# A change to a kernel

A Trainium2 kernel in raw Bass. Each change is traced through the code before it is run; then its result is given, and at the end why.

## The inputs

From the reference program:

~~~python
kernel_name = 'mk_xattn_ffn_d1_seqx_r4_f7578e'
_drawn_inputs = setup_inputs
def setup_inputs(seed: int=0):
    np.random.seed(seed)
    _w = jnp.asarray
    def _rec_inputs():
        import jax
        import jax.numpy as jnp
        _rk = jax.random.key(seed)
        x = 7.22e-05 + 1 * jax.random.normal(jax.random.fold_in(_rk, 1), (4, 512, 512), jnp.float32)
        _lenS = 512 - jax.random.randint(jax.random.fold_in(_rk, 7), (4,), 0, max(1, 512 // 4) + 1, jnp.int32)
        _lenS2 = 512 - jax.random.randint(jax.random.fold_in(_rk, 8), (4,), 0, max(1, 512 // 4) + 1, jnp.int32)
        _ctx_2048P = jax.random.normal(jax.random.fold_in(_rk, 11), (4, 16, 512), jnp.float32)
        _ctx_2048c = jax.random.dirichlet(jax.random.fold_in(_rk, 511), 0.3 * jnp.ones((16,), jnp.float32), (4, 512))
        _ctx_2048t = jnp.einsum('bsk,bkd->bsd', _ctx_2048c, _ctx_2048P)
        _ctx_2048t = _ctx_2048t * jax.lax.rsqrt(jnp.mean(jnp.square(_ctx_2048t)) + 1e-12) * 0.953939
        ctx_2048 = 4.13588e-05 + 0.999923 * (_ctx_2048t + 0.3 * jax.random.normal(jax.random.fold_in(_rk, 611), (4, 512, 512), jnp.float32))
        return (x, ctx_2048)
    x, ctx_2048 = _rec_inputs()
    def _L0_xattn_setup():
        import jax, jax.numpy as jnp
        import numpy as np
        N_HEAD = 8
        ALPHA = 5.0
        EPS = 1e-12
        def _l2norm(x, axis):
            n = jnp.sqrt(jnp.sum(x * x, axis=axis, keepdims=True))
            return x / jnp.maximum(n, EPS)
        key = jax.random.key(seed)
        kq, kk, kv = jax.random.split(key, 3)
        B, D, T = (4, 256, 512)
        q = jax.random.normal(kq, (B, D, T), dtype=jnp.float32)
        k = jax.random.normal(kk, (B, D, T), dtype=jnp.float32)
        v = jax.random.normal(kv, (B, D, T), dtype=jnp.float32)
        return {'q': q, 'k': k, 'v': v}
    _L0_xattn_all = _L0_xattn_setup()
    _L0_xattn_in = {k: v for k, v in _L0_xattn_all.items() if k in ()}
    del _L0_xattn_all
    def _L0_ffn_setup():
        import jax, jax.numpy as jnp
        import numpy as np
        B, T, D, E, H = (4, 512, 512, 4, 2048)
        TOPK = 2
        CAPACITY_FACTOR = 1
        key = jax.random.key(seed)
        k0, k1, k2, k3 = jax.random.split(key, 4)
        x = jax.random.normal(k0, (B, T, D), dtype=jnp.float32)
        Wg = jax.random.normal(k1, (D, E), dtype=jnp.float32) * 0.02
        bg = jnp.zeros((E,), dtype=jnp.float32)
        W1 = jax.random.normal(k2, (E, D, H), dtype=jnp.float32) * (1.0 / np.sqrt(D))
        W2 = jax.random.normal(k3, (E, H, D), dtype=jnp.float32) * (1.0 / np.sqrt(H))
        return {'x': x, 'Wg': Wg, 'bg': bg, 'W1': W1, 'W2': W2}
    _L0_ffn_all = _L0_ffn_setup()
    _L0_ffn_in = {k: v for k, v in _L0_ffn_all.items() if k in ('Wg', 'bg', 'W1', 'W2')}
    del _L0_ffn_all
    return {'x': x, 'ctx_2048': ctx_2048, 'L0_ffn_Wg': _L0_ffn_in['Wg'], 'L0_ffn_bg': _L0_ffn_in['bg'], 'L0_ffn_W1': _L0_ffn_in['W1'], 'L0_ffn_W2': _L0_ffn_in['W2']}
def setup_inputs(seed=0):
    import zlib
    import numpy as np
    out = dict(_drawn_inputs(seed))
    spreads = {'L0_ffn_bg': (0.0, 0.1)}
    factors = {}
    for name, (base, spread) in spreads.items():
        noise = np.random.default_rng([zlib.crc32(name.encode()), seed]).standard_normal(out[name].shape)
        drawn = base * np.exp(spread * noise) if base else spread * noise
        out[name] = jnp.asarray(drawn.astype(out[name].dtype))
    for name, factor in factors.items():
        out[name] = (out[name] * factor).astype(out[name].dtype)
    return out
~~~

## The kernel

This version passes the check below. Parts that the changes do not touch are left out, as marked.

~~~python
from contextlib import ExitStack
import concourse.bass as bass
from concourse import mybir
F32 = mybir.dt.float32
F32R = mybir.dt.float32r
BF16 = mybir.dt.bfloat16
I32 = mybir.dt.int32
U32 = mybir.dt.uint32
ALU = mybir.AluOpType
ACT = mybir.ActivationFunctionType
AX_X = mybir.AxisListType.X
P = 128
B, S, D = 4, 512, 512
HEADS = 8
DH = S // HEADS
ALPHA = 5.0
NORM_EPS2 = 1e-24
LN_EPS = 1e-5
N_TOK = B * S
UNITS = N_TOK // P
TT = D // P
E, H = 4, 2048
CAP = N_TOK // E
ST = CAP // P
KD = D // P
MT = H // P
CHUNK_M = 2
CHUNKS = MT // CHUNK_M
RAW_BUFS, SPLIT_BUFS = 2, 4
AHEAD = 2
XT_AT = 8
CW = CHUNK_M * P
HALF = KD * CW
KEY_LO, KEY_RANGE, WAYS, ROUNDS = -17.0, 34.0, 32, 6
KEY_CLAMP = 16.64
KEY_OUT = -128.0
NO_SLOT = 4096.0
PAY = 3
NO_TOKEN = 2.0 * N_TOK
EARLY = UNITS - 2
NARROW = 64
REP = NARROW // 2
C_IDENT, C_BEFORE, C_ONES, C_BLOCK, C_IOTA = (P * n for n in range(5))
C_KVEC = 5 * P
C_PICK = C_KVEC + 1
C_TOK = C_PICK + E
C_TIE = C_TOK + UNITS
C_OFFD = C_TIE + E * E
C_RESET = C_OFFD + E * E
C_ALL = C_RESET + E * 2 * UNITS
# ... lines 51 to 67 left out
def xattn_moe_kernel(nc, x, ctx_in, Wg, bg, W1, W2, consts, out):
    x_rows = x.rearrange("b s d -> (b s) d")
    c_rows = ctx_in.rearrange("b s d -> (b s) d")
    out_rows = out.rearrange("b s d -> (b s) d")
    x2n_dram = nc.dram_tensor("x2n_dram", (N_TOK, D), F32, kind="Internal").ap()
    with ExitStack() as stack:
        def sem(name):
            return stack.enter_context(nc.semaphore(name))
        def keep(name, shape, dt=F32):
            return stack.enter_context(nc.sbuf_tensor(name, shape, dt))
# ... lines 78 to 126 left out
        with ExitStack() as phase:
            def att(name, shape, dt=F32):
                return phase.enter_context(nc.sbuf_tensor(name, shape, dt))
            x_all = att("x_all", [P, UNITS, D])
            c_sb = [att(f"c_sb{n}", [P, D]) for n in range(2)]
            c_sq = att("c_sq", [P, D])
            x_norm = att("x_norm", [P, D])
# ... lines 134 to 161 left out
        with ExitStack() as phase:
            def ffn(name, shape, dt=F32):
                return phase.enter_context(nc.sbuf_tensor(name, shape, dt))
# ... lines 165 to 172 left out
        four = stack.enter_context(nc.psum_tensor("four", [P, 4, 512], F32))
        two = [stack.enter_context(nc.psum_tensor(f"two{n}", [P, 512], F32)) for n in range(2)]
        bank_t = stack.enter_context(nc.psum_tensor("bank_t", [P, 512], F32))
        bank_m = stack.enter_context(nc.psum_tensor("bank_m", [P, 512], F32))
# ... lines 177 to 183 left out
        x_in = [sem(f"x_in{n}") for n in range(2)]
        c_in = [sem(f"c_in{n}") for n in range(2)]
        v_ones = sem("v_ones")
        power_set = sem("power_set")
# ... lines 188 to 193 left out
        k_split = sem("k_split")
        xn_done = sem("xn_done")
        csq_done = sem("csq_done")
        xsq_done = sem("xsq_done")
        xt_done = sem("xt_done")
# ... lines 199 to 224 left out
        x2n_done = sem("x2n_done")
        x2t_ready = sem("x2t_ready")
        x2t_taken = sem("x2t_taken")
        logit_ready = sem("logit_ready")
        logit_done = sem("logit_done")
        x2_stored = sem("x2_stored")
        x2n_stored = [sem(f"x2n_stored{n}") for n in range(2)]
# ... lines 232 to 256 left out
        xt_ready = sem("xt_ready")
        xthi_done = sem("xthi_done")
        xt_split = sem("xt_split")
        acc_ready = sem("acc_ready")
        y_done = sem("y_done")
        scattered = sem("scattered")
        block = stack.enter_context(nc.Block())
        def number(u):
            return 2 * u[0] + u[1]
        def after(u):
            return (u[0], 1) if u[1] == 0 else (u[0] + 1, 0)
        def before(u):
            return (u[0], 0) if u[1] == 1 else (u[0] - 1, 1)
        def run_units(engine, unit):
            last = UNITS // 2 - 1
            unit((0, 0), 0, 2)
            unit((0, 1), 1, 2)
            unit((1, 0), 2, 2)
            with engine.Fori(1, last - 1) as h:
                unit((h, 1), 3, 2)
                unit((h + 1, 0), 3, 2)
            unit((last - 1, 1), 3, 2)
            unit((last, 0), 3, 1)
            unit((last, 1), 3, 0)
        def run_experts(engine, expert):
            with engine.Fori(0, E - 1) as e:
                expert(e, False)
            expert(E - 1, True)
        def raw_halves(n):
            return (raw[n][:, 0:HALF].rearrange("p (k c) -> p k c", k=KD),
                    raw[n][:, HALF:2 * HALF].rearrange("p (m d) -> p m d", m=CHUNK_M))
        @block.sync
        def _(sp):
            def load_unit(u):
                n = number(u)
                sp.dma_start(c_sb[u[1]][:, :], c_rows[bass.ds(n * P, P), :]).then_inc(c_in[u[1]], 16)
                sp.dma_start(x_all[:, bass.ds(n, 1), :],
                             x_rows[bass.ds(n * P, P), :].rearrange("p (a d) -> p a d", a=1)
                             ).then_inc(x_in[u[1]], 16)
            def load_chunk(e, c):
                n = c % RAW_BUFS
                up, down = raw_halves(n)
                sp.dma_start(up, W1[bass.ds(e, 1), :, c * CW:(c + 1) * CW]
                             .rearrange("a (k p) c -> p (a k) c", p=P)).then_inc(raw_in[n], 16)
                sp.dma_start(down, W2[bass.ds(e, 1), c * CW:(c + 1) * CW, :]
                             .rearrange("a (m p) d -> p (a m) d", p=P)).then_inc(raw_in[n], 16)
            load_unit((0, 0))
            sp.dma_start(cst[:, :], consts).then_inc(cst_in, 16)
            load_unit((0, 1))
            sp.dma_start(wg_e[:, :, :], Wg.rearrange("(k p) e -> p k e", p=P)).then_inc(wg_in, 16)
            sp.dma_start(bgb[:, :], bg.rearrange("(a e) -> a e", a=1).broadcast_to([P, E])).then_inc(bg_in, 16)
            def store_unit(u):
                n = number(u)
                sp.wait_ge(x2_done, n + 1)
                sp.dma_start(out_rows[bass.ds(n * P, P), :].rearrange("p (a d) -> p a d", a=1),
                             x_all[:, bass.ds(n, 1), :]).then_inc(x2_stored, 16)
                sp.wait_ge(x2n_done, n + 1)
                sp.dma_start(x2n_dram[bass.ds(n * P, P), :], x2n[u[1]][:, :]).then_inc(x2n_stored[u[1]], 16)
            def load_next(u):
                n = number(u)
                sp.wait_ge(k_split, n - 1)
                sp.wait_ge(v_ready, n - 1)
                sp.wait_ge(xn_done, n - 1)
                load_unit(u)
            for c in range(RAW_BUFS):
                load_chunk(0, c)
            load_next((1, 0))
            with sp.Fori(1, UNITS // 2 - 1) as h:
                load_next((h, 1))
                store_unit((h - 1, 0))
                load_next((h + 1, 0))
                store_unit((h - 1, 1))
            end = UNITS // 2 - 1
            load_next((end, 1))
            for u in ((end - 1, 0), (end - 1, 1), (end, 0), (end, 1)):
                store_unit(u)
            def expert(e, last):
                for c in range(CHUNKS):
                    k = c + RAW_BUFS
                    if last and k >= CHUNKS:
                        break
                    sp.wait_ge(wlo_done, e * CHUNKS + c + 1)
                    load_chunk(e if k < CHUNKS else e + 1, k % CHUNKS)
            run_experts(sp, expert)
            sp.wait_ge(x2_stored, 16 * UNITS)
            for n in range(2):
                sp.wait_ge(x2n_stored[n], 16 * UNITS // 2)
            sp.wait_ge(scattered, 16 * ST * E)
        @block.gpsimd
        def _(pool):
            def inv_sqrt(dst, src, n):
                return nc.gpsimd.tensor_tensor(dst, src, power[:, 0:n], ALU.pow)
# ... lines 349 to 351 left out
            pool.wait_ge(power_set, 1)
            def prepare(u):
                pool.wait_ge(var_done, number(u) + 1)
                inv_sqrt(rstd[:, :], var_e[:, :], 1).then_inc(rstd_done, 1)
            def query_norms(u):
                pool.wait_ge(ssq_floor, number(u) + 1)
                inv_sqrt(rnorm[u[1]][:, 1, :, :].rearrange("p t h -> p (t h)"), ss_max[:, 8:16], 8
                         ).then_inc(rq_done, 1)
            def key_norms(u):
                pool.wait_ge(ssk_floor, number(u) + 1)
                inv_sqrt(rnorm[u[1]][:, 0, :, :].rearrange("p t h -> p (t h)"), ss_max[:, 0:8], 8
                         ).then_inc(rk_done, 1)
            def key_remainders(u, behind):
                n = number(u)
                pool.wait_ge(khi_done, n + 1)
                if behind:
                    pool.wait_ge(rstd2_done, n - 1)
                else:
                    pool.wait_ge(rk_done, n + 1)
                for h in range(2):
                    if h == 1:
                        pool.wait_ge(k_half, n + 1)
                    ch = slice(DH * h, DH * (h + 1))
                    nc.gpsimd.tensor_tensor(k_hl[h][u[1]][DH * (1 - h):DH * (2 - h), :], c_sb[u[1]][ch, :],
                                                   k_hl[h][u[1]][ch, :].bitcast(F32), ALU.subtract
                                                   ).then_inc(k_split if h else k_half, 1)
                pool.wait_ge(k_split, n + 1)
            def finish(u):
                n = number(u)
                pool.wait_ge(var2_done, n + 1)
                inv_sqrt(rstd2[:, :], var2_e[:, :], 1).then_inc(rstd2_done, 1)
            prepare((0, 0))
            query_norms((0, 0))
            prepare((0, 1))
            key_norms((0, 0))
            key_remainders((0, 0), False)
            def unit(u, behind, ahead):
                if ahead:
                    query_norms(after(u))
                if ahead > 1:
                    prepare(after(after(u)))
                if ahead:
                    if behind:
                        pool.wait_ge(exp_done, TT * number(u))
                    key_norms(after(u))
                if behind:
                    finish(before(u))
                if ahead:
                    key_remainders(after(u), behind > 0)
            run_units(pool, unit)
            finish((UNITS // 2 - 1, 1))
            for c in range(AHEAD):
                pool.wait_ge(whi_done, c + 1)
                nc.gpsimd.tensor_tensor(w_lo[c][:, :], raw[c][:, :], w_hi[c][:, :].bitcast(F32), ALU.subtract
                                        ).then_inc(wlo_done, 1)
            pool.wait_ge(logit_done, UNITS)
            pool.wait_ge(x2_stored, 16 * UNITS)
            for n in range(2):
                pool.wait_ge(x2n_stored[n], 16 * UNITS // 2)
            nc.gpsimd.memset(x_got[:, :, :], 0.0).then_inc(got_clear, 1)
            nc.gpsimd.memset(o_got[:, :, :], 0.0).then_inc(got_clear, 1)
            pool.wait_ge(got_clear, 2)
            def gather_x(e):
                pool.wait_ge(idx_done, e + 1)
                for t in range(ST):
                    nc.gpsimd.indirect_dma_start(
                        x_got[:, t, :], None, x2n_dram,
                        bass.IndirectOffsetOnAxis(idx_all[:, e, t:t + 1], 0),
                        bounds_check=N_TOK - 1, oob_is_err=False).then_inc(x_gathered[t], 16)
            gather_x(0)
            for e in range(E):
# ... lines 423 to 427 left out
                for t in range(ST):
                    nc.gpsimd.indirect_dma_start(
                        o_got[:, t, :], None, out_rows,
                        bass.IndirectOffsetOnAxis(idx_all[:, e, t:t + 1], 0),
                        bounds_check=N_TOK - 1, oob_is_err=False).then_inc(o_gathered, 16)
                for t in range(ST):
                    pool.wait_ge(y_done, ST * (e + 1) + t + 1)
                    nc.gpsimd.indirect_dma_start(
                        out_rows, bass.IndirectOffsetOnAxis(idx_all[:, e, t:t + 1], 0), o_got[:, t, :], None,
                        bounds_check=N_TOK - 1, oob_is_err=False).then_inc(scattered, 16)
        @block.scalar
        def _(act):
            def square_queries(u, reused):
                n = number(u)
                act.wait_ge(xt_done, n + 1)
                if reused:
                    act.wait_ge(ssq_done, n)
                nc.scalar.activation(x_sq[:, :], bank_m[:, :], ACT.Square).then_inc(xsq_done, 1)
            def take_v(u, behind):
                n = number(u)
                act.wait_ge(v_ready, n + 1)
                if behind > 1:
                    act.wait_ge(pv_done, TT * (n - 1))
                nc.scalar.activation(v_t[u[1]][:, :, 0:4:3, :],
                                     bank_t[:, :].rearrange("p (t h d) -> p t h d", t=TT, h=2),
                                     ACT.Copy).then_inc(v_taken, 1)
                if behind:
                    act.wait_ge(ssk_done, n)
                nc.scalar.activation(c_sq[:, :], bank_t[:, :], ACT.Square).then_inc(csq_done, 1)
            def round_keys(u, reused):
                n = number(u)
                act.wait_ge(c_in[u[1]], 16 * (u[0] + 1))
                if reused:
                    act.wait_ge(scores_ready, TT * (n - 1))
                for h in range(2):
                    ch = slice(DH * h, DH * (h + 1))
                    last = nc.scalar.activation(k_hl[h][u[1]][ch, :], c_sb[u[1]][ch, :], ACT.Copy)
                last.then_inc(khi_done, 1)
            def repeat_queries(u):
                act.wait_ge(q_done, number(u) + 1)
                for h in range(2):
                    last = nc.scalar.activation(q_hh[h][u[1]][DH * (1 - h):DH * (2 - h), :],
                                                q_f[DH * h:DH * (h + 1), :], ACT.Copy)
                last.then_inc(q_twice, 1)
            def exponentials(u, t, reused):
                g = TT * number(u) + t
                act.wait_ge(scores_ready, g + 1)
                if reused:
                    act.wait_ge(pv_done, g - 1)
                for h in range(2):
                    last = nc.scalar.activation(prob[h][t % 2][:, :], s_ps[:, 2 * (t % 2) + h, :], ACT.Exp,
                                                scale=rnorm[u[1]][:, 0, t, h:h + 1])
                last.then_inc(exp_done, 1)
            def take_o(u, reused):
                n = number(u)
                act.wait_ge(pv_done, TT * (n + 1))
                if reused:
                    act.wait_ge(on_done, n)
                nc.scalar.activation(p_sum[0:DH, :], o_ps[0][DH:P, :], ACT.Copy)
                nc.scalar.activation(p_sum[DH:P, :], o_ps[1][0:DH, :], ACT.Copy).then_inc(sum_taken, 1)
                nc.scalar.activation(o_sb[0:DH, :], o_ps[0][0:DH, :], ACT.Copy)
                nc.scalar.activation(o_sb[DH:P, :], o_ps[1][DH:P, :], ACT.Copy).then_inc(o_taken, 1)
            def take_x2t(u):
                act.wait_ge(x2t_ready, number(u) + 1)
                nc.scalar.activation(x2n_t[:, :, :], bank_t[:, :].rearrange("p (k t) -> p k t", k=KD),
                                     ACT.Copy).then_inc(x2t_taken, 1)
            round_keys((0, 0), False)
            act.wait_ge(v_ones, 2)
            square_queries((0, 0), False)
            take_v((0, 0), 0)
            repeat_queries((0, 0))
            square_queries((0, 1), True)
            act.wait_ge(rk_done, 1)
            def unit(u, behind, ahead):
                exponentials(u, 0, behind > 0)
                if ahead:
                    take_v(after(u), behind + 1)
                exponentials(u, 1, behind > 0)
                if ahead:
                    round_keys(after(u), behind > 0)
                exponentials(u, 2, True)
                if ahead:
                    repeat_queries(after(u))
                exponentials(u, 3, True)
                if behind:
                    take_x2t(before(u))
                if ahead > 1:
                    square_queries(after(after(u)), True)
                take_o(u, behind > 0)
                if ahead:
                    act.wait_ge(rk_done, number(u) + 2)
            run_units(act, unit)
            def split_hi(e, c):
                act.wait_ge(raw_in[c % RAW_BUFS], 32 * ((CHUNKS // RAW_BUFS) * e + c // RAW_BUFS + 1))
                nc.scalar.activation(w_hi[c % SPLIT_BUFS][:, :], raw[c % RAW_BUFS][:, :], ACT.Copy
                                     ).then_inc(whi_done, 1)
            for c in range(AHEAD):
                split_hi(0, c)
            take_x2t((UNITS // 2 - 1, 1))
            act.wait_ge(margin_done, 2)
            nc.scalar.activation(p_exp[:, :, :], margin[:, :, :], ACT.Exp, scale=-1.0).then_inc(e_neg, 1)
            for t in range(ST):
                act.wait_ge(xt_ready, t + 1)
                nc.scalar.activation(xt_hi[:, 0, :, t * P:(t + 1) * P],
                                     (bank_t, bank_m)[t % 2][:, :].rearrange("p (k t) -> p k t", k=KD),
                                     ACT.Copy).then_inc(xthi_done, 1)
            def expert(e, last):
                for m in range(MT):
                    n = MT * e + m
                    act.wait_ge(z_ready, n + 1)
                    nc.scalar.activation(h_f[m % 2][:, :], z_ps[m % 2][:, :], ACT.Gelu)
                    nc.scalar.activation(h_hi[m % 2][:, :], z_ps[m % 2][:, :], ACT.Gelu).then_inc(gelu_done, 1)
                    if m % CHUNK_M == 0:
                        c = m // CHUNK_M + AHEAD
                        if c < CHUNKS:
                            split_hi(e, c)
                        elif not last:
                            split_hi(e + 1, c - CHUNKS)
            run_experts(act, expert)
        @block.vector
        def _(dve):
            def statistics(u):
                n = number(u)
                dve.wait_ge(x_in[u[1]], 16 * (u[0] + 1))
                nc.vector.bn_stats(stats[:, :], x_all[:, bass.ds(n, 1), :].rearrange("p a d -> p (a d)")
                                   ).then_inc(bn_done, 1)
                dve.wait_ge(bn_done, n + 1)
                nc.vector.memset(pad[:, :], 0.0)
                nc.vector.bn_aggr(mv[:, :], stats[:, :]).then_inc(mv_done, 1)
                dve.wait_ge(mv_done, n + 1)
                nc.vector.tensor_scalar(var_e[:, :], mv[:, 1:2], LN_EPS, None, ALU.add).then_inc(var_done, 1)
            def normalize(u):
                n = number(u)
                dve.wait_ge(rstd_done, n + 1)
                nc.vector.tensor_scalar(x_norm[:, :], x_all[:, bass.ds(n, 1), :].rearrange("p a d -> p (a d)"),
                                        mv[:, 0:1], rstd[:, 0:1], ALU.subtract, ALU.mult).then_inc(xn_done, 1)
            def sum_query_squares(u):
                n = number(u)
                dve.wait_ge(xsq_done, n + 1)
                nc.vector.tensor_reduce(ss[:, 8:16], x_sq[:, :].rearrange("p (g d) -> p g d", d=DH), AX_X,
                                        ALU.add).then_inc(ssq_done, 1)
                dve.wait_ge(ssq_done, n + 1)
                nc.vector.tensor_scalar(ss_max[:, 8:16], ss[:, 8:16], NORM_EPS2, None, ALU.max
                                        ).then_inc(ssq_floor, 1)
            def sum_key_squares(u):
                n = number(u)
                dve.wait_ge(csq_done, n + 1)
                nc.vector.tensor_reduce(ss[:, 0:8], c_sq[:, :].rearrange("p (g d) -> p g d", d=DH), AX_X,
                                        ALU.add).then_inc(ssk_done, 1)
                dve.wait_ge(ssk_done, n + 1)
                nc.vector.tensor_scalar(ss_max[:, 0:8], ss[:, 0:8], NORM_EPS2, None, ALU.max
                                        ).then_inc(ssk_floor, 1)
            def take_logits(u):
                n = number(u)
                dve.wait_ge(logit_ready, n + 1)
                nc.vector.tensor_tensor(logits[:, bass.ds(n, 1), :].rearrange("p a e -> p (a e)"),
                                        bank_t[:, 0:E], bgb[:, :], ALU.add).then_inc(logit_done, 1)
            def queries(u, follow, reused):
                n = number(u)
                dve.wait_ge(rq_ready, n + 1)
                if reused:
                    dve.wait_ge(q_twice, n)
                nc.vector.scalar_tensor_tensor(q_f[:, :], x_norm[:, :], ALPHA, bank_m[:, :], ALU.mult, ALU.mult
                                               ).then_inc(q_done, 1)
                dve.wait_ge(q_done, n + 1)
                for h in range(2):
                    ch = slice(DH * h, DH * (h + 1))
                    last = nc.vector.tensor_copy(q_hh[h][u[1]][ch, :], q_f[ch, :])
                last.then_inc(qhi_done, 1)
                if follow is not None:
                    normalize(follow)
                dve.wait_ge(qhi_done, n + 1)
                for h in range(2):
                    ch = slice(DH * h, DH * (h + 1))
                    last = nc.vector.tensor_tensor(q_lo[u[1]][ch, :], q_f[ch, :],
                                                   q_hh[h][u[1]][ch, :].bitcast(F32), ALU.subtract)
                last.then_inc(q_split, 1)
            def widen_queries(u):
                dve.wait_ge(rq_done, number(u) + 1)
                nc.vector.tensor_copy(wide_q[:, :, :, :], rnorm[u[1]][:, 1, :, :].unsqueeze(3)
                                      .broadcast_to([P, TT, 2, DH])).then_inc(wq_done, 1)
            def invert_sums(u):
                n = number(u)
                dve.wait_ge(sum_taken, n + 1)
                nc.vector.reciprocal(p_inv[:, :], p_sum[:, :]).then_inc(inv_done, 1)
            def residual(u):
                n = number(u)
                xu = x_all[:, bass.ds(n, 1), :].rearrange("p a d -> p (a d)")
                dve.wait_ge(o_taken, n + 1)
                dve.wait_ge(inv_done, n + 1)
                nc.vector.tensor_tensor(o_norm[:, :], o_sb[:, :], p_inv[:, :], ALU.mult).then_inc(on_done, 1)
                dve.wait_ge(on_done, n + 1)
                nc.vector.tensor_tensor(xu, xu, o_norm[:, :], ALU.add).then_inc(x2_done, 1)
                dve.wait_ge(x2_done, n + 1)
                nc.vector.memset(pad[:, :], 0.0)
                nc.vector.bn_stats(stats2[:, :], xu).then_inc(bn2_done, 1)
                dve.wait_ge(bn2_done, n + 1)
                nc.vector.memset(pad2[:, :], 0.0)
                nc.vector.bn_aggr(mv2[:, :], stats2[:, :]).then_inc(mv2_done, 1)
                dve.wait_ge(mv2_done, n + 1)
                nc.vector.tensor_scalar(var2_e[:, :], mv2[:, 1:2], LN_EPS, None, ALU.add).then_inc(var2_done, 1)
            def normalize_x2(u, reused):
                n = number(u)
                xu = x_all[:, bass.ds(n, 1), :].rearrange("p a d -> p (a d)")
                dve.wait_ge(rstd2_done, n + 1)
                if reused:
                    dve.wait_ge(x2n_stored[u[1]], 16 * u[0])
                nc.vector.tensor_scalar(x2n[u[1]][:, :], xu, mv2[:, 0:1], rstd2[:, 0:1], ALU.subtract, ALU.mult
                                        ).then_inc(x2n_done, 1)
            dve.wait_ge(cst_in, 16)
            dve.wait_ge(bg_in, 16)
            dve.wait_ge(wg_in, 16)
            nc.vector.tensor_copy(wg[:, :, :].rearrange("p k (r e) -> p k r e", e=E),
                                  wg_e[:, :, :].unsqueeze(2).broadcast_to([P, KD, NARROW // E, E])
                                  ).then_inc(wg_done, 1)
            nc.vector.tensor_copy(before_b[:, :], cst[:, C_BEFORE:C_BEFORE + P]).then_inc(bf_done, 1)
            nc.vector.tensor_copy(ones_b[:, :], cst[:, C_ONES:C_ONES + P]).then_inc(bf_done, 1)
            nc.vector.tensor_copy(block_b[:, :], cst[:, C_BLOCK:C_BLOCK + P]).then_inc(bf_done, 1)
            statistics((0, 0))
            normalize((0, 0))
            sum_query_squares((0, 0))
            statistics((0, 1))
            widen_queries((0, 0))
            sum_key_squares((0, 0))
            queries((0, 0), (0, 1), False)
            def unit(u, behind, ahead):
                if ahead:
                    sum_query_squares(after(u))
                if ahead > 1:
                    statistics(after(after(u)))
                if behind:
                    invert_sums(before(u))
                if ahead:
                    sum_key_squares(after(u))
                    widen_queries(after(u))
                if behind:
                    residual(before(u))
                    normalize_x2(before(u), behind > 2)
                if ahead:
                    queries(after(u), after(after(u)) if ahead > 1 else None, True)
                if behind and ahead:
                    take_logits(before(u))
            run_units(dve, unit)
            end = (UNITS // 2 - 1, 1)
            done = [0]
            def put(ins):
                done[0] += 1
                ins.then_inc(step, 1)
            def link(ins):
                put(ins)
                dve.wait_ge(step, done[0])
            def keys_of(a, b):
                four_d = [P, b - a, E, E]
                l_j = logits[:, a:b, :].unsqueeze(2).broadcast_to(four_d)
                l_i = logits[:, a:b, :].unsqueeze(3).broadcast_to(four_d)
                tie = cst[:, C_TIE:C_TIE + E * E].rearrange("p (i j) -> p i j", i=E).unsqueeze(1).broadcast_to(four_d)
                offd = cst[:, C_OFFD:C_OFFD + E * E].rearrange("p (i j) -> p i j", i=E).unsqueeze(1).broadcast_to(four_d)
# ... lines 685 to 695 left out
                nc.vector.tensor_tensor(margin[:, a:b, :], logits[:, a:b, :], other[:, a:b, :], ALU.subtract
                                        ).then_inc(margin_done, 1)
                dve.wait_ge(margin_done, 1 if a == 0 else 2)
                link(nc.vector.tensor_scalar(clamped[:, a:b, :], margin[:, a:b, :], KEY_CLAMP, -KEY_CLAMP,
                                             ALU.min, ALU.max))
                link(nc.vector.tensor_tensor(key[:, a:b, :], clamped[:, a:b, :], key_b[:, a:b, :], ALU.add))
                nc.vector.tensor_copy(key_w[:, a:b, :, :], key[:, a:b, :].unsqueeze(3).broadcast_to([P, b - a, E, WAYS])
                                      ).then_inc(key_done, 1)
            dve.wait_ge(logit_done, EARLY)
            keys_of(0, EARLY)
            take_logits(before(end))
            invert_sums(end)
            residual(end)
            normalize_x2(end, True)
            width = KEY_RANGE / WAYS
            put(nc.vector.memset(low[:, :], KEY_LO))
# ... lines 712 to 714 left out
            put(nc.vector.tensor_scalar(junk[:, 0:EARLY * P], four_flat[:, 0:EARLY * P], thr[:, 0:1], None,
                                        ALU.is_ge, ALU.add, accum_out=count0[:, :]))
            take_logits(end)
            dve.wait_ge(logit_done, UNITS)
            keys_of(EARLY, UNITS)
            dve.wait_ge(e_neg, 1)
            link(nc.vector.tensor_scalar(p_exp[:, :, :], p_exp[:, :, :], 1.0, None, ALU.add))
            put(nc.vector.reciprocal(p_sel[:, :, :], p_exp[:, :, :]))
            for r in range(ROUNDS):
                n_keys = count[:, 0:1]
                if r == 0:
# ... lines 726 to 731 left out
                    put(nc.vector.tensor_tensor(p_lo[:, :, :], p_sel[:, :, :], p_hi[:, :, :].bitcast(F32),
                                                ALU.subtract))
                else:
                    link(nc.vector.tensor_scalar(junk[:, :], four_flat, thr[:, 0:1], None,
                                                 ALU.is_ge, ALU.add, accum_out=count[:, :]))
# ... lines 737 to 782 left out
            def one_hot(e, a, b):
                shape = [P, b - a, P]
                nc.vector.tensor_tensor(onehot[e % 2][:, a:b, :],
                                        cst[:, C_IOTA:C_IOTA + P].unsqueeze(1).broadcast_to(shape),
                                        s_lo[:, e, a:b].unsqueeze(2).broadcast_to(shape), ALU.is_equal
                                        ).then_inc(oh_done, 1)
            def payload(a, b):
                shape = [P, b - a, UNITS, ST]
                link(nc.vector.tensor_tensor(sel[:, a:b, :, :], s_hi[:, a:b, :].unsqueeze(3).broadcast_to(shape),
                                             cst[:, C_IOTA:C_IOTA + ST].unsqueeze(1).unsqueeze(1).broadcast_to(shape),
                                             ALU.is_equal))
                tok = cst[:, C_TOK:C_TOK + UNITS].unsqueeze(1).unsqueeze(3).broadcast_to(shape)
                hi, lo = (part[:, :, a:b].bitcast(F32).rearrange("p t e -> p e t").unsqueeze(3).broadcast_to(shape)
                          for part in (p_hi, p_lo))
                for n, what in enumerate((tok, hi, lo)):
                    nc.vector.tensor_tensor(pay[:, a:b, :, :, n], sel[:, a:b, :, :], what, ALU.mult
                                            ).then_inc(pay_done, 1)
            def slots_of(e):
                got = four[:, e, 0:ST * PAY].rearrange("p (s c) -> p s c", c=PAY)
                dve.wait_ge(found_ready, e + 1)
                nc.vector.tensor_scalar(idx_all[:, e, :], got[:, :, 0], NO_TOKEN, None, ALU.add).then_inc(idx_done, 1)
                nc.vector.tensor_reduce(prob_all[:, e, :], got[:, :, 1:PAY], AX_X, ALU.add).then_inc(prob_done, 1)
# ... lines 805 to 815 left out
            def split_lo(e, c):
                n = CHUNKS * e + c
                dve.wait_ge(whi_done, n + 1)
                nc.vector.tensor_tensor(w_lo[c % SPLIT_BUFS][:, :], raw[c % RAW_BUFS][:, :],
                                        w_hi[c % SPLIT_BUFS][:, :].bitcast(F32), ALU.subtract
                                        ).then_inc(wlo_done, 1)
            def split_tokens(e, t, parity):
                g = ST * e + t
                bank = (bank_t, bank_m)[t % 2][:, :].rearrange("p (a k t) -> p a k t", a=1, k=KD)
                hi = xt_hi[:, bass.ds(parity, 1), :, t * P:(t + 1) * P]
                lo = xt_lo[:, bass.ds(parity, 1), :, t * P:(t + 1) * P]
                dve.wait_ge(xt_ready, g + 1)
                nc.vector.tensor_copy(hi, bank).then_inc(xthi_done, 1)
                dve.wait_ge(xthi_done, g + 1)
                nc.vector.tensor_tensor(lo, bank, hi.bitcast(F32), ALU.subtract).then_inc(xt_split, 1)
# ... lines 831 to 838 left out
            def expert(e, last):
                for m in range(MT):
# ... lines 841 to 843 left out
                    if m % CHUNK_M == 0:
# ... lines 845 to 847 left out
                        elif not last:
                            split_lo(e + 1, c - CHUNKS)
                    if not last and XT_AT <= m < XT_AT + ST:
                        split_tokens(e + 1, m - XT_AT, (e + 1) % 2)
                dve.wait_ge(o_gathered, 16 * ST * (e + 1))
                for t in range(ST):
                    dve.wait_ge(acc_ready, ST * e + t + 1)
                    nc.vector.scalar_tensor_tensor(o_got[:, t, :], acc_ps[:, t, :], prob_all[:, bass.ds(e, 1), t],
                                                   o_got[:, t, :], ALU.mult, ALU.add).then_inc(y_done, 1)
            run_experts(dve, expert)
        @block.tensor
        def _(pe):
            def transpose_queries(u):
                pe.wait_ge(xn_done, number(u) + 1)
                for t in range(TT):
                    last = nc.tensor.transpose(bank_m[:, t * P:(t + 1) * P], x_norm[:, t * P:(t + 1) * P], ident)
                last.then_inc(xt_done, 1)
            def values(u):
                pe.wait_ge(c_in[u[1]], 16 * (u[0] + 1))
                for t in range(TT):
                    last = nc.tensor.transpose(bank_t[:, t * P:(t + 1) * P], c_sb[u[1]][:, t * P:(t + 1) * P],
                                               ident)
                last.then_inc(v_ready, 1)
            def spread_queries(u):
                pe.wait_ge(wq_done, number(u) + 1)
                for t in range(TT):
                    last = nc.tensor.transpose(bank_m[:, t * P:(t + 1) * P],
                                               wide_q[:, t, :, :].rearrange("p h d -> p (h d)"), ident)
                last.then_inc(rq_ready, 1)
            def scores(u, t, reused):
                if reused:
                    pe.wait_ge(exp_done, TT * number(u) + t - 1)
                for h in range(2):
                    ch = slice(DH * h, DH * (h + 1))
                    keys = slice(t * P, (t + 1) * P)
                    bank = s_ps[:, 2 * (t % 2) + h, :]
                    nc.tensor.matmul(bank, k_hl[h][u[1]][:, keys], q_hh[h][u[1]][:, :], start=True, stop=False)
                    last = nc.tensor.matmul(bank, k_hl[h][u[1]][ch, keys], q_lo[u[1]][ch, :], start=False, stop=True)
                last.then_inc(scores_ready, 1)
            def weighted_values(u, t):
                pe.wait_ge(exp_done, TT * number(u) + t + 1)
                for h in range(2):
                    last = nc.tensor.matmul(o_ps[h][:, :], v_t[u[1]][:, t, 2 * h:2 * h + 2, :]
                                            .rearrange("p a d -> p (a d)"), prob[h][t % 2][:, :],
                                            start=(t == 0), stop=(t == TT - 1))
                last.then_inc(pv_done, 1)
            def transpose_x2(u):
                pe.wait_ge(x2n_done, number(u) + 1)
                for k in range(KD):
                    last = nc.tensor.transpose(bank_t[:, k * P:(k + 1) * P], x2n[u[1]][:, k * P:(k + 1) * P],
                                               ident)
                last.then_inc(x2t_ready, 1)
            def router_logits(u):
                pe.wait_ge(x2t_taken, number(u) + 1)
                for k in range(KD):
                    last = nc.tensor.matmul(bank_t[:, 0:NARROW], x2n_t[:, k, :], wg[:, k, :],
                                            start=(k == 0), stop=(k == KD - 1))
                last.then_inc(logit_ready, 1)
            pe.wait_ge(cst_in, 16)
            pe.wait_ge(wg_done, 1)
            pe.wait_ge(bf_done, 3)
            transpose_queries((0, 0))
            values((0, 0))
            spread_queries((0, 0))
            pe.wait_ge(q_done, 1)
            transpose_queries((0, 1))
            pe.wait_ge(q_split, 1)
            pe.wait_ge(q_twice, 1)
            pe.wait_ge(k_split, 1)
            scores((0, 0), 0, False)
            def unit(u, behind, ahead):
                n = number(u)
                scores(u, 1, behind > 0)
                if ahead:
                    if behind > 1:
                        pe.wait_ge(logit_done, n - 1)
                    else:
                        pe.wait_ge(csq_done, n + 1)
                    values(after(u))
                if behind:
                    pe.wait_ge(o_taken, n)
                else:
                    pe.wait_ge(v_taken, 1)
                weighted_values(u, 0)
                scores(u, 2, True)
                weighted_values(u, 1)
                if ahead:
                    spread_queries(after(u))
                scores(u, 3, True)
                weighted_values(u, 2)
                if behind:
                    pe.wait_ge(csq_done, n + (2 if ahead else 1))
                    transpose_x2(before(u))
                if ahead > 1:
                    pe.wait_ge(q_done, n + 2)
                    transpose_queries(after(after(u)))
                weighted_values(u, 3)
                if behind:
                    router_logits(before(u))
                if ahead:
                    pe.wait_ge(q_split, n + 2)
                    pe.wait_ge(q_twice, n + 2)
                    pe.wait_ge(k_split, n + 2)
                    scores(after(u), 0, True)
            run_units(pe, unit)
            end = (UNITS // 2 - 1, 1)
            def transpose_keys(a, b, part):
                pe.wait_ge(key_done, part)
                for t in range(a, b):
                    last = nc.tensor.transpose(four[:, t // 4, (t % 4) * P:(t % 4 + 1) * P],
                                               key_w[:, t, :, :].rearrange("p e w -> p (e w)"), ident)
                last.then_inc(key_t, 1)
            pe.wait_ge(exp_done, TT * UNITS)
            transpose_keys(0, EARLY, 1)
            pe.wait_ge(logit_done, UNITS - 1)
            transpose_x2(end)
            router_logits(end)
            transpose_keys(EARLY, UNITS, 2)
            for r in range(ROUNDS):
                pe.wait_ge(enough_done, r + 1)
                nc.tensor.matmul(bank_m[:, 0:1], block_b[:, :], enough[:, :], start=True, stop=True
                                 ).then_inc(n_ready, 1)
            pe.wait_ge(pick_done, 1)
            nc.tensor.matmul(bank_t[:, 0:E], cst[:, C_ONES:C_ONES + P], lowpick[:, :], start=True, stop=True
                             ).then_inc(t_ready, 1)
            pe.wait_ge(mask_done, 1)
            flat = E * 2 * UNITS
            mask_flat = mask[:, :, :, :].rearrange("p e g t -> p (e g t)")
            nc.tensor.matmul(two[0][:, flat:2 * flat], ones_b[:, :], mask_flat, start=True, stop=True)
            nc.tensor.matmul(two[0][:, 0:flat], before_b[:, :], mask_flat, start=True, stop=True
                             ).then_inc(pre_ready, 1)
            def find(e):
                pe.wait_ge(pay_done, PAY if e == 0 else 2 * PAY)
                for t in range(UNITS):
                    if t % (UNITS // 2) == 0:
                        pe.wait_ge(oh_done, 1 + t // (UNITS // 2) if e == 0 else e + 2)
                    last = nc.tensor.matmul(four[:, e, 0:ST * PAY], onehot[e % 2][:, t, :],
                                            pay[:, e, t, :, :].rearrange("p s c -> p (s c)"),
                                            start=(t == 0), stop=(t == UNITS - 1))
                last.then_inc(found_ready, 1)
            def transpose_tokens(t):
                bank = (bank_t, bank_m)[t % 2]
                for k in range(KD):
                    last = nc.tensor.transpose(bank[:, k * P:(k + 1) * P], x_got[:, t, k * P:(k + 1) * P], ident)
                last.then_inc(xt_ready, 1)
            def up(e, m, parity):
                pe.wait_ge(wlo_done, CHUNKS * e + m // CHUNK_M + 1)
                c, z = (m // CHUNK_M) % SPLIT_BUFS, z_ps[m % 2]
                for k in range(KD):
                    w = slice(k * CW + (m % CHUNK_M) * P, k * CW + (m % CHUNK_M + 1) * P)
                    x_h = xt_hi[:, bass.ds(parity, 1), k, :].rearrange("p a t -> p (a t)")
                    x_l = xt_lo[:, bass.ds(parity, 1), k, :].rearrange("p a t -> p (a t)")
                    nc.tensor.matmul(z[:, :], w_hi[c][:, w], x_h, start=(k == 0), stop=False)
                    nc.tensor.matmul(z[:, :], w_hi[c][:, w], x_l, start=False, stop=False)
                    last = nc.tensor.matmul(z[:, :], w_lo[c][:, w], x_h, start=False, stop=(k == KD - 1))
                last.then_inc(z_ready, 1)
# ... lines 1004 to 1030 left out
            def expert(e, last):
                for m in range(MT):
# ... lines 1033 to 1037 left out
                    down(e, m)
                    if not last and XT_AT <= m < XT_AT + ST:
                        pe.wait_ge(x_gathered[m - XT_AT], 16 * (e + 2))
                        pe.wait_ge(xt_split, ST * (e + 1) + m - XT_AT - 1)
                        transpose_tokens(m - XT_AT)
            run_experts(pe, expert)
_INS = ["x", "ctx_2048", "L0_ffn_Wg", "L0_ffn_bg", "L0_ffn_W1", "L0_ffn_W2"]
def kernel(**inputs):
# ... lines 1046 to 1050 left out
    for name, a in [(n, np.ascontiguousarray(inputs[n])) for n in _INS] + [("consts", constants())]:
        arrays[f"in_{name}"] = a
        args.append(nc.dram_tensor(f"in_{name}", a.shape, F32, kind="ExternalInput").ap())
    out = nc.dram_tensor("out_0", (B, S, D), F32, kind="ExternalOutput").ap()
# ... lines 1055 to 1058 left out
~~~

## The check

Each version is built for the chip and then run in the instruction-level simulator with its race detector on. The run must end, and the outputs must be finite and agree with the reference within bounds. A version can fail by a data race, a semaphore race, a deadlock, NaN or inf, wrong values, a read of memory that it has not written, or a refusal by the build. The simulator fills memory that was never written with NaN and refuses most reads of bytes that still belong to an earlier tile. The race detector takes semaphore waits and drains, with what follows from them, as order. Queue order serves between TensorE's matmuls and transposes, except in the row-tile case below; on another engine it does not order a compute instruction's write after an earlier compute instruction's read, whatever the distance. It also counts as data races, when nothing orders them, two engines on one PSUM bank and 32-partition quadrant, reads included; two matmuls from different row tiles of one tiling mode into one bank and quadrant; and two Pool instructions in which different Q7 cores both read or both write the same 16 partitions, the cores being counted from each operand's start partition. A wait on an engine's compute instruction covers its earlier compute instructions. Most reads of SBUF or PSUM bytes last written under another tensor's name are refused, padding included.

## Change 1, to the kernel above

~~~diff
--- before.py
+++ after.py
@@ -269,12 +269,12 @@
             return (u[0], 0) if u[1] == 1 else (u[0] - 1, 1)
         def run_units(engine, unit):
             last = UNITS // 2 - 1
-            unit((0, 0), 0, 2)
-            unit((0, 1), 1, 2)
-            unit((1, 0), 2, 2)
+            unit((0, 0), 0, 3)
+            unit((0, 1), 1, 3)
+            unit((1, 0), 2, 3)
             with engine.Fori(1, last - 1) as h:
-                unit((h, 1), 3, 2)
-                unit((h + 1, 0), 3, 2)
+                unit((h, 1), 3, 3)
+                unit((h + 1, 0), 3, 3)
             unit((last - 1, 1), 3, 2)
             unit((last, 0), 3, 1)
             unit((last, 1), 3, 0)
@@ -287,12 +287,13 @@
                     raw[n][:, HALF:2 * HALF].rearrange("p (m d) -> p m d", m=CHUNK_M))
         @block.sync
         def _(sp):
-            def load_unit(u):
-                n = number(u)
-                sp.dma_start(c_sb[u[1]][:, :], c_rows[bass.ds(n * P, P), :]).then_inc(c_in[u[1]], 16)
+            def load_x(u):
+                n = number(u)
                 sp.dma_start(x_all[:, bass.ds(n, 1), :],
                              x_rows[bass.ds(n * P, P), :].rearrange("p (a d) -> p a d", a=1)
                              ).then_inc(x_in[u[1]], 16)
+            def load_c(u):
+                sp.dma_start(c_sb[u[1]][:, :], c_rows[bass.ds(number(u) * P, P), :]).then_inc(c_in[u[1]], 16)
             def load_chunk(e, c):
                 n = c % RAW_BUFS
                 up, down = raw_halves(n)
@@ -300,10 +301,12 @@
                              .rearrange("a (k p) c -> p (a k) c", p=P)).then_inc(raw_in[n], 16)
                 sp.dma_start(down, W2[bass.ds(e, 1), c * CW:(c + 1) * CW, :]
                              .rearrange("a (m p) d -> p (a m) d", p=P)).then_inc(raw_in[n], 16)
-            load_unit((0, 0))
+            load_x((0, 0))
+            load_c((0, 0))
             sp.dma_start(cst[:, :], consts).then_inc(cst_in, 16)
-            load_unit((0, 1))
             sp.dma_start(wg_e[:, :, :], Wg.rearrange("(k p) e -> p k e", p=P)).then_inc(wg_in, 16)
+            load_x((0, 1))
+            load_c((0, 1))
             sp.dma_start(bgb[:, :], bg.rearrange("(a e) -> a e", a=1).broadcast_to([P, E])).then_inc(bg_in, 16)
             def store_unit(u):
                 n = number(u)
@@ -314,10 +317,11 @@
                 sp.dma_start(x2n_dram[bass.ds(n * P, P), :], x2n[u[1]][:, :]).then_inc(x2n_stored[u[1]], 16)
             def load_next(u):
                 n = number(u)
+                sp.wait_ge(xn_done, n - 1)
+                load_x(u)
                 sp.wait_ge(k_split, n - 1)
                 sp.wait_ge(v_ready, n - 1)
-                sp.wait_ge(xn_done, n - 1)
-                load_unit(u)
+                load_c(u)
             for c in range(RAW_BUFS):
                 load_chunk(0, c)
             load_next((1, 0))
@@ -381,15 +385,13 @@
                 pool.wait_ge(var2_done, n + 1)
                 inv_sqrt(rstd2[:, :], var2_e[:, :], 1).then_inc(rstd2_done, 1)
             prepare((0, 0))
+            prepare((0, 1))
             query_norms((0, 0))
-            prepare((0, 1))
             key_norms((0, 0))
             key_remainders((0, 0), False)
+            prepare((1, 0))
+            query_norms((0, 1))
             def unit(u, behind, ahead):
-                if ahead:
-                    query_norms(after(u))
-                if ahead > 1:
-                    prepare(after(after(u)))
                 if ahead:
                     if behind:
                         pool.wait_ge(exp_done, TT * number(u))
@@ -398,6 +400,10 @@
                     finish(before(u))
                 if ahead:
                     key_remainders(after(u), behind > 0)
+                if ahead > 2:
+                    prepare(after(after(after(u))))
+                if ahead > 1:
+                    query_norms(after(after(u)))
             run_units(pool, unit)
             finish((UNITS // 2 - 1, 1))
             for c in range(AHEAD):
@@ -505,18 +511,19 @@
                 exponentials(u, 1, behind > 0)
                 if ahead:
                     round_keys(after(u), behind > 0)
+                if behind > 1:
+                    take_x2t(before(before(u)))
                 exponentials(u, 2, True)
+                exponentials(u, 3, True)
                 if ahead:
                     repeat_queries(after(u))
-                exponentials(u, 3, True)
-                if behind:
-                    take_x2t(before(u))
                 if ahead > 1:
                     square_queries(after(after(u)), True)
                 take_o(u, behind > 0)
                 if ahead:
                     act.wait_ge(rk_done, number(u) + 2)
             run_units(act, unit)
+            take_x2t((UNITS // 2 - 1, 0))
             def split_hi(e, c):
                 act.wait_ge(raw_in[c % RAW_BUFS], 32 * ((CHUNKS // RAW_BUFS) * e + c // RAW_BUFS + 1))
                 nc.scalar.activation(w_hi[c % SPLIT_BUFS][:, :], raw[c % RAW_BUFS][:, :], ACT.Copy
@@ -645,28 +652,31 @@
             nc.vector.tensor_copy(block_b[:, :], cst[:, C_BLOCK:C_BLOCK + P]).then_inc(bf_done, 1)
             statistics((0, 0))
             normalize((0, 0))
+            statistics((0, 1))
             sum_query_squares((0, 0))
-            statistics((0, 1))
             widen_queries((0, 0))
             sum_key_squares((0, 0))
             queries((0, 0), (0, 1), False)
+            statistics((1, 0))
+            sum_query_squares((0, 1))
             def unit(u, behind, ahead):
-                if ahead:
-                    sum_query_squares(after(u))
-                if ahead > 1:
-                    statistics(after(after(u)))
                 if behind:
                     invert_sums(before(u))
                 if ahead:
+                    widen_queries(after(u))
                     sum_key_squares(after(u))
-                    widen_queries(after(u))
                 if behind:
                     residual(before(u))
-                    normalize_x2(before(u), behind > 2)
                 if ahead:
                     queries(after(u), after(after(u)) if ahead > 1 else None, True)
-                if behind and ahead:
-                    take_logits(before(u))
+                if behind:
+                    normalize_x2(before(u), behind > 2)
+                if behind > 1:
+                    take_logits(before(before(u)))
+                if ahead > 2:
+                    statistics(after(after(after(u))))
+                if ahead > 1:
+                    sum_query_squares(after(after(u)))
             run_units(dve, unit)
             end = (UNITS // 2 - 1, 1)
             done = [0]
@@ -919,8 +929,8 @@
                 n = number(u)
                 scores(u, 1, behind > 0)
                 if ahead:
-                    if behind > 1:
-                        pe.wait_ge(logit_done, n - 1)
+                    if behind > 2:
+                        pe.wait_ge(logit_done, n - 2)
                     else:
                         pe.wait_ge(csq_done, n + 1)
                     values(after(u))
@@ -930,20 +940,20 @@
                     pe.wait_ge(v_taken, 1)
                 weighted_values(u, 0)
                 scores(u, 2, True)
+                if behind > 1:
+                    pe.wait_ge(csq_done, n + (2 if ahead else 1))
+                    transpose_x2(before(before(u)))
                 weighted_values(u, 1)
                 if ahead:
                     spread_queries(after(u))
                 scores(u, 3, True)
+                if behind > 1:
+                    router_logits(before(before(u)))
                 weighted_values(u, 2)
-                if behind:
-                    pe.wait_ge(csq_done, n + (2 if ahead else 1))
-                    transpose_x2(before(u))
                 if ahead > 1:
                     pe.wait_ge(q_done, n + 2)
                     transpose_queries(after(after(u)))
                 weighted_values(u, 3)
-                if behind:
-                    router_logits(before(u))
                 if ahead:
                     pe.wait_ge(q_split, n + 2)
                     pe.wait_ge(q_twice, n + 2)
@@ -957,8 +967,11 @@
                     last = nc.tensor.transpose(four[:, t // 4, (t % 4) * P:(t % 4 + 1) * P],
                                                key_w[:, t, :, :].rearrange("p e w -> p (e w)"), ident)
                 last.then_inc(key_t, 1)
+            pe.wait_ge(logit_done, UNITS - 2)
+            transpose_x2(before(end))
             pe.wait_ge(exp_done, TT * UNITS)
             transpose_keys(0, EARLY, 1)
+            router_logits(before(end))
             pe.wait_ge(logit_done, UNITS - 1)
             transpose_x2(end)
             router_logits(end)
~~~

### Trace

1. The diff, hunk by hunk.
 - `run_units`: `ahead` becomes 3 for units 0 to 12; units 13, 14, 15 keep 2, 1, 0.
 - `load_x`/`load_c`: `load_unit` is split; touches `x_all`, `c_sb`, `x_in`, `c_in`, with `xn_done`, `k_split`, `v_ready` waits. The prologue order of loads changes.
 - Pool: `prepare` runs three units ahead, `query_norms` two, both at the end of the unit (`rstd`, `rnorm[..][:,1]`).
 - Scalar: `take_x2t` lags two units, before exponential 2; `repeat_queries` moves after exponential 3; a tail `take_x2t((7,0))` is added.
 - Vector: `statistics` and `sum_query_squares` move to the end; `normalize_x2` goes after `queries`; `take_logits` lags two units.
 - Tensor: the `logit_done` wait becomes `n - 2`; `transpose_x2` and `router_logits` lag two units (`bank_t`); the tail gains unit 14.

2. Trip counts. UNITS = 16, last = 7. Units 0, 1, 2 run, then h = 1..5 gives 3..12, then 13, 14, 15. `statistics` in the prologue covers 0, 1, 2; units 0..12 cover 3..15. `sum_query_squares` covers 0, 1, then 2..15 from units 0..13. `take_logits` at `behind > 1` covers 0..13 in units 2..15, which fits `logit_done >= EARLY` = 14 before `keys_of(0, EARLY)`. Every count is complete.

3. Loads. Can two loads on one `x_in` be in flight together? `load_x(n)` waits `xn_done >= n - 1`, so unit n-2 was normalized, and its `statistics` had waited for its load. `load_c(n)` waits for `k_split` and `v_ready` of unit n-2, both readers of that `c_sb`; scalar's `khi_done` precedes `k_split`. `x_all` has a slot per unit. These hold.

4. Does the longer lead stall SP? In unit n vector needs x of n+3. SP reaches it after `load_c(n+2)` and `store_unit(n-1)`. The store needs `x2_done` n and `x2n_done` n, both issued in vector's unit n before `statistics(n+3)`. No cycle there.

5. Statistics scratch. `bn_aggr` of n+3 overwrites `mv`, which `normalize(n+2)` read. The load's wait only reaches `xn_done` n+2, one short of that normalize. However `dve.wait_ge(bn_done, n + 1)` inside `statistics` names a later vector instruction and covers the earlier normalize. `var_e` was consumed before `rstd_done`, which that normalize awaited. `rstd` is rewritten only after the new `var_done`, again later than normalize.

6. Query path. `query_norms(n+2)` writes `rnorm[n%2][:,1]` after `ssq_floor`, later on vector than `widen_queries(n)`. `ss_max[:,8:16]` is rewritten after `rq_done` of n+1 was awaited. `wide_q` is rewritten after `queries(n)` awaited `rq_ready`. `bank_m` is handed over by `wq_done` and `q_done`, and `x_norm` by `xsq_done`. The prologue is consistent: `prepare((0,1))` needs only `statistics((0,1))`, now before the sums.

7. Scalar moves. `repeat_queries(n+1)` after exponential 3 blocks nothing that exponential 3 needs; `scores(u, 3)` uses unit n's queries. `take_x2t(n-2)` waits for a transpose that needs `csq_done` n+2, incremented earlier in that scalar unit, and `x2n_done` n-1 from vector's unit n-1. No cycle. `x2n_t` is safe because each new `x2t_ready` follows the previous router matmuls in tensor order.

8. `x2n` slots. `normalize_x2(n-1)` overwrites the data of n-3. Tensor read it in its unit n-1, and vector's `take_logits(n-3)` there waited on `logit_ready`; the store is covered by `x2n_stored`. This is ordered.

9. `bank_t`, middle trip n = 5. `values(6)` waits `logit_done >= 3`, so vector has read logits 0..2. Then `csq_done >= 7` and `transpose_x2(3)`, `x2t_taken`, `router_logits(3)`, and vector's `take_logits(3)`, which unit 6 awaits with `logit_done >= 4`. For n = 2, nothing was in the bank but values, and `csq_done` suffices. Unit 14: `values(15)` waits `logit_done >= 12`, then `router_logits(12)` writes `bank_t[:, 0:64]`.

10. `bank_t`, last trip n = 15. `ahead` is 0, so `pe.wait_ge(logit_done, n - 2)` and `values` are both skipped. Tensor reaches `transpose_x2(13)`, writing all of `bank_t`. What orders this after vector's read in `take_logits(12)`? The transpose's own wait is `x2n_done >= 14`, the increment of `normalize_x2(13)` in vector's unit 14. In the new vector order that instruction precedes `take_logits(before(before(u)))`, which is `take_logits(12)` in that same unit. So it covers nothing of the read.

11. Other waits tensor makes between `router_logits(12)` and that transpose, each tested:
 - `q_split >= 16`, `q_twice >= 16`: `queries(15)` in vector's unit 14, before `normalize_x2(13)`.
 - `k_split >= 16`: Pool's remainders for 15, after `rstd2_done` 14 and so `var2_done` 14, from `residual(13)`, earlier too.
 - `o_taken >= 15`: scalar's `take_o(14)`, whose `on_done` 14 also comes from `residual(13)`.
 - `exp_done` up to 61 for unit 15: scalar waited `rk_done` 16, reached through `ssk_floor` 16, early in vector's unit 14.
 - `csq_done >= 16`: `take_v(15)` waited `ssk_done` 15, from vector's unit 13.
 None follows `take_logits(12)`. In the old order the corresponding wait `x2n_done >= 15` came from vector's unit 15, after `take_logits(13)` of unit 14, so it covered the read.

12. Is the pair a conflict by itself? Vector reads `bank_t[:, 0:4]` on all partitions; tensor writes the same bytes, bank and quadrants. The Trainium skill, on the PSUM buffer, says two engines on one bank and quadrant at once raise a collision, without arbitration.

13. Tail. Tensor waits `logit_done >= 14` before `transpose_x2(14)` and `logit_done >= 15` before `transpose_x2(15)`. `transpose_keys(0, EARLY, 1)` needs `key_done` 1, which vector gives before it wants logits 14. Scalar takes 14, then 15. The tail closes; `keys_of` is partly left out, but its printed part needs only the first 14 logits.

14. Weighing. Counts, loads, scratch buffers and the tail hold. In unit 15 the `logit_done` wait is lost with `ahead`, while the swap of `normalize_x2` and `take_logits` removes the order that had stood in for it. The race detector works on waits, so timing should not hide the pair. The forecast is a data race on `bank_t` between `transpose_x2(13)` and the logits read of unit 12.

Verdict before the run: it fails with a data race (chance of passing: 5 in 100).

### Result

The version failed with a data race.

~~~text
PsumBankConflict: PSUM bank conflict (core 0): PE WRITE(bank_t) and the earlier DVE READ(bank_t) both use PSUM bank 6, partitions 0-31, and nothing orders them: the earlier instruction is DVE instruction #383 and engine PE is only synchronized with DVE instructions through #382.
Prior Instruction I-1671 : DVE TensorTensor wait:S[logit_ready]>=13 out=[dt.float32@logits_set+48:[[64, 128], [1, 4]]] in=[dt.float32@bank_t_set:[[512, 128], [1, 4]], dt.float32@bgb_set:[[4, 128], [1, 4]]] op=AluOpType.add  update:S[logit_done]++1
Current Instruction I-2690 :  PE Matmult wait:S[x2n_done]>=14 out=[dt.float32@bank_t_set:[[512, 128], [1, 128]]] in=[dt.float32@cst_set:[[821, 128], [1, 128]], dt.float32@x2n1_set:[[512, 128], [1, 128]]] start_tensor_calc=True stop_tensor_calc=True is_transpose=True tile_size=(128, 128) tile_position=(0, 0) 
~~~

## Trying a fix

Steps 10 and 11 found this fault. The message's PE write with `x2n_done>=14` is `transpose_x2(13)`; the DVE read with `logit_ready>=13` is `take_logits(12)`, instruction #383. PE is synchronized only through #382, so unit 15 must wait for 13 counts of `logit_done`.

~~~diff
--- before.py
+++ after.py
@@ -943,4 +943,6 @@
                 if behind > 1:
                     pe.wait_ge(csq_done, n + (2 if ahead else 1))
+                    if not ahead:
+                        pe.wait_ge(logit_done, n - 2)
                     transpose_x2(before(before(u)))
                 weighted_values(u, 1)
~~~

In unit 15 `n - 2` is 13, the count that `take_logits(12)` completes, so its read precedes the transpose. Units with `ahead` already wait at `values`, and the tail waits for 14 and 15. No deadlock appears: that read needs `router_logits(12)`, queued in unit 14. Count 14 needs `router_logits(13)`, queued after the new wait, so no semaphore race appears either. A second hidden fault in left-out lines remains the main risk. Chance of passing: 90 in 100.

The patched version passed the check.

The run passed, so the added wait removed the reported conflict and nothing behind it showed; the patched version was not run on a chip. The patch cures the fault and gives up no part of the change. "must wait for 13 counts" is too strong: any wait ordered after `take_logits(12)` would serve. "Units with `ahead` already wait at `values`" is false of `logit_done` in unit 2, which has no earlier logits read to guard.

## Why change 1 failed

The deciding rule is that two engines on one PSUM bank and quadrant need an order by waits; it comes from the check and the message. Before the change, unit 15 transposed unit 14, and its `x2n_done` 15 came from vector's unit 15, after `take_logits(13)` in unit 14, so that read was covered.

The Trainium skill's PSUM page says that hardware does not arbitrate such a collision but raises an error, so a chip is exposed whenever the two overlap; whether its timing makes them overlap is not run.

The trace in hindsight. The forecast was right. Steps 10 and 11 decided it and hold: step 10 found the order lost in unit 15, and step 11 closed every other path; its values (`o_taken` 15, `exp_done` 61, `csq_done` 16, `ssk_done` 15) recount correctly. Step 14 is false where it blames a swap of `normalize_x2` and `take_logits`: the old vector order also had `normalize_x2` first. The order was lost because tensor's unit 15 now transposes unit 13 instead of unit 14, so its `x2n_done` wait names an increment of vector's unit 14, where it had named one of unit 15. The patched version, which only adds a wait, supports the closures on loads, scratch buffers, `x2n` slots and the tail in steps 3 to 8 and 13 as far as the check goes. Step 13 said that part of `keys_of` is left out and used only its printed part.

To carry over. When a pipeline stage is moved a unit later and its buffer is guarded by a wait inside `if ahead:`, trace the drain unit where that branch is skipped. Check that some remaining wait names an increment ordered after the last reader, above all where the move makes that wait name an earlier unit's increment.
